# A change to a kernel

A Trainium2 kernel in raw Bass. Each change is traced through the code before it is run; then its result is given, and at the end why.

## The inputs

From the reference program:

~~~python
kernel_name = 'mk_adj_ffn_d1_adj_r2_1af256'
~~~

The reference program's inputs, by name, type and shape:

~~~text
x: float32 [8192, 128]
adj: float32 [8192, 8192]
L0_gnn_gcn_w: float32 [128, 128]
L0_gnn_gcn_b: float32 [128]
L0_gnn_ln_g: float32 [128]
L0_gnn_ln_b: float32 [128]
L0_gnn_w_in: float32 [128, 512]
L0_gnn_conv_w: float32 [256, 4]
L0_gnn_conv_b: float32 [256]
L0_gnn_w_xp: float32 [256, 40]
L0_gnn_w_dt: float32 [8, 256]
L0_gnn_b_dt: float32 [256]
L0_gnn_A_log: float32 [256, 16]
L0_gnn_D_skip: float32 [256]
L0_gnn_w_out: float32 [256, 128]
L0_ffn_W1: float32 [128, 512]
L0_ffn_b1: float32 [512]
L0_ffn_Wg: float32 [512, 8]
L0_ffn_bg: float32 [8]
L0_ffn_Wd: float32 [8, 512, 128]
L0_ffn_bd: float32 [8, 128]
~~~

## The kernel

This version passes the check below. Parts that the changes do not touch are left out, as marked.

~~~python
from contextlib import ExitStack
import concourse.bass as bass
from concourse import mybir
P = 128
T = 512
SLOTS = 16
GROUP = 2
RING = 4
BC_RING = 4
EPS = 1e-5
TAPS = 4
EXPERTS = 8
PICKS = 4
FLUSH = 5
REC = 2 * P + 2
OUT_SLOTS = (0, 10, 11, 12)
EVEN = (2,) * SLOTS
SHARE = (3, 3, 2, 3, 2, 2, 2, 1, 2, 2, 0, 3, 2, 3, 0, 2)
MAIN = {-2: EVEN, -1: (0, 1, 1, 0, 0, 1, 0, 0, 5, 1, 0, 1, 1, 1, 1, 0),
        0: (0, 0, 0, 0, 0, 0, 0, 3, 2, 2, 3, 2, 2, 3, 3, 3),
        1: (0, 0, 0, 2, 2, 2, 2, 2, 2, 2, 2, 2, 2, 2, 2, 2),
        2: (0, 0, 2, 2, 2, 2, 2, 2, 2, 2, 2, 2, 2, 2, 2, 2),
        3: (0, 3, 2, 2, 2, 2, 2, 2, 2, 2, 2, 2, 2, 2, 2, 3)}
LEAD = {0: (4, 3, 3, 3, 3, 3), 1: (4, 3, 2), 2: (3, 3), 3: (4,)}
FRONT = {0: (7, 7, 7, 7, 8, 8, 9, 10, 11, 12, 12, 13, 14, 15, 15, 15),
# ... lines 26 to 28 left out
ALU = mybir.AluOpType
ACT = mybir.ActivationFunctionType
# ... lines 31 to 34 left out
AX = mybir.AxisListType.X
BASE = 1 << 20
EXP_LN_SET = "natural_log_exp_and_others"
COLS = {}
# ... lines 39 to 43 left out
NCOLS = _at
def gnn_mamba_moe(nc, x_rows, x_cols, adj, vecs, consts, sel, gcn_w, w_in, w_xp, w_dt, w_out, W1, Wg, Wd, bd, out):
    J = x_rows.shape[1]
    N = x_cols.shape[1]
    TILES = N // T
    GROUPS = J // GROUP
    BLOCKS = T // P
    BATCHES = TILES - 4
    SPACE = EXPERTS * 2048
    assert TILES % 2 == 0 and TILES >= 6 and GROUPS % RING == 0 and GROUP * GROUPS == J
    with ExitStack() as ctx:
        def sb(name, shape, dt=F32):
            return ctx.enter_context(nc.sbuf_tensor(name, shape, dt))
        def bank(name, n=1):
            return ctx.enter_context(nc.psum_tensor(name, [P, n, T], F32))
# ... lines 59 to 85 left out
        bc_dram = nc.dram_tensor("bc_dram", (2, SLOTS, 2, T), F32)
# ... lines 87 to 94 left out
        H = sb("H", [P, 4, T])
# ... lines 96 to 105 left out
        bins = nc.dram_tensor("bins", (SPACE + EXPERTS * P, REC), F32)
        wd_rows = nc.dram_tensor("wd_rows", (EXPERTS, P, 4 * P + P // 2), F32)
        bd_parts = sb("bd_parts", [EXPERTS, 3, P], BF16)
        rec = sb("rec", [P, 2, BLOCKS, REC])
        xn_rows, x1_rows = rec[:, :, :, 0:P], rec[:, :, :, P:2 * P]
# ... lines 111 to 132 left out
        out_at = sb("out_at", [P, 2, PICKS], U32)
        got = sb("got", [P, 2, PICKS, REC])
# ... lines 135 to 137 left out
        o_sb = sb("o_sb", [P, 2, PICKS, P])
        late_ = nodes[:].rearrange("p j d -> p (j d)")
        def carve(first, n):
            return late_[:, first:first + n]
# ... lines 142 to 156 left out
        ps_e = bank("ps_e", 2)
        x_flat = x_rows.rearrange("p j c -> (p j) c")
        def vec(name, j=0, n=1):
            first = COLS[name][0] + j
            return vec_sb[:, first:first + n]
        def scratch(e, n):
            return (hidden, h_c)[e].rearrange("p a b n -> p (a b n)")[:, 0:n * P].rearrange("p (j d) -> p j d", d=P)
        def h_bank(k):
            return (ps_e[:, 0], ps_e[:, 1], ps_y[:, 0], ps_f[:, 1])[k]
        def lane_of(f):
            return ((front_a, H3, ps_f), (bt_sb, H2, ps_e))[f % 2]
        def rows_of(f):
            return (got[:, 0], got[:, 1], got_late[:, 0], got_late[:, 1], got[:, 0])[f]
        def experts_of(f):
            return (wd_ring[:, 0], wd_ring[:, 1], wd_late, wd_ring[:, 0], wd_ring[:, 1])[f]
        def dense_bank(n):
            return (ps_adj[:, 0], inject[:, 0], inject[:, 1], ps_y[:, 0])[n]
        def over_halves(ap):
            return ap.unsqueeze(1).broadcast_to([P, 2, T])
        def over_experts(ap):
            return ap.unsqueeze(2).broadcast_to([P, BLOCKS, EXPERTS])
        def over_picks(ap):
            return ap.unsqueeze(2).broadcast_to([P, EXPERTS, PICKS])
        def over_turns(ap):
            return ap.rearrange("p e m -> p (e m)").unsqueeze(1).broadcast_to([P, PICKS, EXPERTS * PICKS])
        def cells(ap):
            return ap.rearrange("p b c -> p (b c)")
        def over_blocks(ap):
            return ap.unsqueeze(1).broadcast_to([P, BLOCKS, EXPERTS])
        PER = {}
        def sem(name, per=1):
            s = ctx.enter_context(nc.semaphore(name))
            PER[name] = per
            return s
# ... lines 191 to 207 left out
        rows_ready, low_ready, rows_out = sem("rows_ready"), sem("low_ready"), sem("rows_out", 16)
        bc_in = [sem(f"bc_in{k}", 16 * SLOTS // BC_RING) for k in range(BC_RING)]
        dt_done, abs_ready, relu_ready, exp_ready, soft_ready, dt_ready, dtu_ready = (
            sem("dt_done", 2), sem("abs_ready", 2), sem("relu_ready", 2), sem("exp_ready", 2), sem("soft_ready", 2),
            sem("dt_ready"), sem("dtu_ready"))
        decay_ready, inject_ready, scan_ready = (
            sem("decay_ready", SLOTS), sem("inject_ready", SLOTS), sem("scan_ready", SLOTS))
        hc_ready, state_ready, y_step = sem("hc_ready", SLOTS), sem("state_ready", SLOTS), sem("y_step", SLOTS)
        y_ready, wout_done, x_in, x1_ready = sem("y_ready"), sem("wout_done"), sem("x_in", 16), sem("x1_ready")
        stat_step = sem("stat_step", 2 * BLOCKS + 1)
        mean_step, shift_ready = sem("mean_step", 3), sem("shift_ready")
        ln2_ready, rstd2_ready, xn_ready = sem("ln2_ready"), sem("rstd2_ready"), sem("xn_ready", BLOCKS)
        id_step = sem("id_step")
        xt_done, xt_ready = sem("xt_done"), sem("xt_ready")
        h_done, h_ready, logit_done = sem("h_done", 4), sem("h_ready", 4), sem("logit_done")
        gate_step, expo_ready, rank_done = sem("gate_step", 7), sem("expo_ready"), sem("rank_done")
        dest_step, scat_in = sem("dest_step", 5), sem("scat_in", 16 * BLOCKS)
        ctrl_step, flush_step = sem("ctrl_step", 10), sem("flush_step", 15)
        row_in, wd_in, out_in = ([sem(f"{n}{r}", 8 * PICKS) for r in range(2)] for n in ("row_in", "wd_in", "out_in"))
        bt_done, bt_ready = sem("bt_done"), sem("bt_ready")
        bh_done, bh_ready, by_done = sem("bh_done", 4), sem("bh_ready", 4), sem("by_done", PICKS)
        o_ready = sem("o_ready", PICKS + 1)
        row_late, wd_late_in = [sem(f"row_late{f}") for f in range(FLUSH)], [sem(f"wd_late{f}") for f in range(FLUSH)]
        dense_in, coef_ready, coef_t_done, coef_t_ready = (
            sem("dense_in"), sem("coef_ready"), sem("coef_t_done"), sem("coef_t_ready"))
        base_done, unit_done, sum_step, last_out = sem("base_done"), sem("unit_done"), sem("sum_step"), sem("last_out")
        class Count:
            def __init__(self, eng, i):
                self.eng, self.i = eng, i
            def value(self, s, d, n):
                v = (self.i + d) * PER[s.name] + n
                return v if v > 0 else None
            def landed(self, pair, d, r):
                self.wait(pair[r], d, 16 * PICKS - 8 * PICKS * r)
            def wait(self, s, d, n):
                v = self.value(s, d, n)
                if v is not None:
                    self.eng.wait_ge(s, v)
        def stages(i):
            live = lambda k: 0 <= k < TILES
            return dict(adjacency=live(i + 2), front=live(i + 1), mamba=live(i), ffn=live(i - 1), scatter=live(i - 2),
                        batch=0 <= i - 4 < BATCHES, late=0 <= i - 5 < BATCHES)
        def bodies(eng, body):
            for i in range(-2, TILES):
                body(i, i % 2, **stages(i))
        def by_scalar(i):
            return 5 <= i < TILES - 1
        def by_vector(eng, i):
            return Count(eng, i if i < 5 else i - (TILES - 6))
        def groups_at(i, s):
            found, tile = [], i + 1
            for table in (LEAD, MAIN):
                counts = table.get(i, () if table is LEAD else SHARE)
                if 0 <= tile < TILES and counts:
                    first = GROUPS - sum(counts) if table is LEAD else 0
                    at = first + sum(counts[:s])
                    found += [(tile, g) for g in range(at, at + (counts[s] if s < len(counts) else 0))]
                tile += 1
            return found
        def next_state(s, mamba, front):
            if s + 1 < SLOTS:
                return ((0, s + 1),) if mamba else ()
            return ((1, 0),) if front else ()
        block = ctx.enter_context(nc.Block())
        @block.sync
        def _(sp):
            def small_weights():
                sp.wait_ge(pad_ready, 1)
                for dst, src in ((vec_sb[:], vecs), (const_sb[:], consts), (gcn_sb[:], gcn_w), (win_sb[:], w_in),
                                 (wxp_sb[:], w_xp), (wdt_sb[:], w_dt[0:40]), (wout_sb[:], w_out), (w1_sb[:], W1), (wg_sb[:, :, 0:EXPERTS], Wg),
                                 (H[0:EXPERTS, 0, 0:P], bd[0:EXPERTS, 0])):
                    sp.dma_start(dst, src).then_inc(weights_in, 16)
            def expert_row(e):
                sp.dma_start(wd_rows.ap()[e, :, 0:4 * P].rearrange("p (k c) -> p k c", k=4), Wd[:, :, e]
                             ).then_inc(table_in, 16)
                sp.dma_start(wd_rows.ap()[e, :, 4 * P:], bd[0:1, 1, 0:P // 2].broadcast_to([P, P // 2])
                             ).then_inc(table_in, 16)
            def fill_first_blocks():
                sp.dma_start(bins.ap()[0:EXPERTS * P].rearrange("(p n) c -> p (n c)", p=P),
                             nodes[:].rearrange("p j d -> p (j d)")[:, 0:EXPERTS * REC]).then_inc(zero_in, 16)
            def fill_behind_tails():
                sp.wait_ge(tail_step, 2)
                for e in range(EXPERTS):
                    first = sp.value_load(tail_at[0:1, e:e + 1], min_val=0, max_val=SPACE - 1)
                    sp.dma_start(bins.ap()[bass.ds(first, P, EXPERTS)], spare).then_inc(swept, 16)
            def load_rows(dst, slot, done):
                for j in range(PICKS):
                    first = sp.value_load(row_at[0:1, slot, j:j + 1], min_val=0, max_val=SPACE - EXPERTS * (P - 1) - 1)
                    sp.dma_start(dst[:, j], bins.ap()[bass.ds(first, P, EXPERTS)]).then_inc(done, 16)
            def load_experts(dst, slot, done):
                for j in range(PICKS):
                    e = sp.value_load(owner[0:1, slot, j:j + 1], min_val=0, max_val=EXPERTS - 1)
                    sp.dma_start(dst[:, j], wd_rows.ap()[bass.ds(e, 1)].rearrange("a p n -> p (a n)")
                                 ).then_inc(done, 16)
            def body(i, p, adjacency, front, mamba, ffn, scatter, batch, late):
                c = Count(sp, i)
                q = 1 - p
                if i == TILES - 2:
                    sp.wait_ge(adj_used, GROUPS * TILES)
                    sp.dma_start(wd_dense, Wd).then_inc(dense_in, 16)
                    sp.dma_start(bd_cells, bd[0:BLOCKS * EXPERTS].rearrange("p b c -> p (b c)")).then_inc(dense_in, 16)
                for s in range(SLOTS):
                    for tile, g in groups_at(i, s):
                        dma = sp.dma_start(ring[:, g % RING], adj[tile, g])
                        used = tile * GROUPS + g - RING + 1
                        if used > 0:
                            dma.wait_op(adj_used, used, "sem-ge")
                        dma.then_inc(ring_in[g % RING], 16)
                        if (tile, g) == (0, RING - 1):
                            small_weights()
                    if i == 1 and s == 0:
                        fill_first_blocks()
                    if i == 3 and s % 2 == 0:
                        expert_row(s // 2)
                    if s == 0 and i == 4:
                        sp.wait_ge(table_in, 16 * 2 * EXPERTS)
                        sp.wait_ge(part_step, 6)
                        sp.dma_start(wd_rows.ap()[:, 0:3, 4 * P:],
                                     bd_parts[:].bitcast(F32)).then_inc(part_in, 16)
                    if s == 9 and batch:
                        sp.wait_ge(zero_in, 16)
                        c.wait(ctrl_step, -4, 10)
                        c.wait(scat_in, -2, 16 * BLOCKS)
                        c.wait(o_ready, -6, PICKS + 1)
                        load_rows(got[:, p], p, row_in[p])
                    if s == 10 and batch:
                        sp.wait_ge(part_in, 16)
                        c.wait(by_done, -6, PICKS)
                        load_experts(wd_ring[:, p], p, wd_in[p])
                    if s == 13 and i == TILES - 1:
                        fill_behind_tails()
                        c.wait(scat_in, -1, 16 * BLOCKS)
                        sp.wait_ge(swept, 16 * EXPERTS)
                        late_rows(0)
                        c.wait(o_ready, -4, PICKS + 1)
                        late_rows(1)
                        late_experts(0, -2)
                        late_experts(1, -2)
                        late_rows(2)
                        late_experts(2, None)
                    if s == (8 if ffn and not front else SLOTS - 1) and mamba:
                        used = c.value(x1_ready, 0, 0)
                        dma = sp.dma_start(x_tile[:], x_flat[i * T:(i + 1) * T, :].rearrange("(b p) c -> p b c", p=P))
                        if used is not None:
                            dma.wait_op(x1_ready, used, "sem-ge")
                        dma.then_inc(x_in, 16)
            def late_rows(f):
                sp.wait_ge(flush_step, 15 * f + 15)
                load_rows(rows_of(f), 2 + f, row_late[f])
            def late_experts(f, d):
                if d is not None:
                    Count(sp, BATCHES + f).wait(by_done, d, PICKS)
                load_experts(experts_of(f), 2 + f, wd_late_in[f])
            bodies(sp, body)
            late_rows(3)
            late_experts(3, -3)
            sp.wait_ge(o_ready, (BATCHES + 1) * (PICKS + 1))
            late_rows(4)
            late_experts(4, -3)
            sp.wait_ge(sum_step, 1 + 9 * BLOCKS)
            sp.dma_start(out[(TILES - 1) * T:, :].rearrange("(b p) c -> p b c", p=P), sums).then_inc(last_out, 16)
            for r in range(2):
                sp.wait_ge(out_in[r], 16 * PICKS * ((BATCHES + FLUSH + 1 - r) // 2))
            sp.wait_ge(last_out, 16)
        @block.gpsimd
        def _(pool):
            def constant(dst, pattern, base, lanes):
                nc.gpsimd.iota(dst, pattern, base=base, channel_multiplier=lanes,
                               allow_small_or_imprecise_dtypes=True).then_inc(start_c, 1)
            constant(lane[:], [[0, 1]], 0, 1)
            constant(need[:], [[0, 1]], BASE + EXPERTS, EXPERTS)
            constant(offset[:], [[0, EXPERTS], [EXPERTS * P, PICKS]], 0, 0)
            constant(head[:], [[1, EXPERTS]], 0, 0)
            constant(bt_sb[:, 0:P], [[1, P]], 0, 0)
            for q in range(2):
                constant(id_col[:, q], [[P, BLOCKS]], q * T - 2 * T, 1)
            def scatter_rows(q, b):
                nc.gpsimd.indirect_dma_start(
                    out=bins.ap(), out_offset=bass.IndirectOffsetOnAxis(ap=dest[:, b:b + 1], axis=0),
                    in_=rec[:, q, b], in_offset=None).then_inc(scat_in, 16)
            def scatter_out(r, j):
                nc.gpsimd.indirect_dma_start(
                    out=out, out_offset=bass.IndirectOffsetOnAxis(ap=out_at[:, r, j:j + 1], axis=0),
                    in_=o_sb[:, r, j], in_offset=None, bounds_check=N - 1, oob_is_err=False).then_inc(out_in[r], 16)
            def body(i, p, adjacency, front, mamba, ffn, scatter, batch, late):
                c = Count(pool, i)
                q = 1 - p
                fast = ffn and not front
                out_slots = (0, 3, 4, 5) if fast else OUT_SLOTS
                for s in range(SLOTS):
                    if late and s in out_slots:
                        c.wait(o_ready, -5, PICKS + 1)
                    if scatter and s == 1:
                        if i == 2:
                            pool.wait_ge(zero_in, 16)
                        c.wait(dest_step, -2, 5)
                        c.wait(xn_ready, -2, BLOCKS)
                        c.wait(id_step, -2, 1)
                    if fast and s in (6, 7):
                        c.wait(dest_step, -1, 5)
                        c.wait(xn_ready, -1, BLOCKS)
                        c.wait(id_step, -1, 1)
                        for b in (2 * s - 12, 2 * s - 11):
                            scatter_rows(q, b)
                    if mamba:
                        c.wait(scan_ready, 0, s + 1)
                        for d, t in next_state(s, mamba, front):
                            c.wait(inject_ready, d, t + 1)
                        c.wait(y_step, 0, s - 1)
                        nc.gpsimd.tensor_tensor(h_c[:, s % 2], hidden[:, s % 2],
                                                over_halves(bc_ring[:, s % BC_RING, 1]), ALU.mult
                                                ).then_inc(hc_ready, 1)
                    if late and s in out_slots:
                        scatter_out(q, out_slots.index(s))
                    if scatter and s in ((1, 2) if fast else (1, 2, 3, 4)):
                        for b in (2 * s - 2, 2 * s - 1) if fast else (s - 1,):
                            scatter_rows(p, b)
                    if fast and s in (10, 11):
                        c.wait(o_ready, -4, PICKS + 1)
                        for j in (2 * s - 20, 2 * s - 19):
                            scatter_out(p, j)
            bodies(pool, body)
            def store_rows(f):
                k = BATCHES + f
                Count(pool, k).wait(o_ready, 0, PICKS + 1)
                for j in range(PICKS):
                    scatter_out(k % 2, j)
            for f in range(FLUSH):
                store_rows(f)
        @block.scalar
        def _(act):
            part = J // 8
            for e in range(8):
                rows = slice(e * part, (e + 1) * part)
                act.dma_start(nodes[:, rows], x_rows[:, rows]).then_inc(node_in[e], 16)
            act.preload_act_table_set(EXP_LN_SET)
            for e in range(9):
                if e < 8:
                    act.wait_ge(node_cen, e + 1)
                    if e >= 2:
                        act.wait_ge(node_var, e - 1)
                    nc.scalar.activation(scratch(e % 2, part), nodes[:, e * part:(e + 1) * part],
                                         ACT.Square).then_inc(node_sq, 1)
                if e:
                    act.wait_ge(node_var, e)
                    rstd = row_rstd[:, (e - 1) * part:e * part]
                    nc.scalar.activation(rstd, rstd, ACT.Ln, bias=eps_col[:, 0:1], scale=1.0 / P).then_inc(node_ln, 1)
                    act.wait_ge(node_ln, e)
                    nc.scalar.activation(rstd, rstd, ACT.Exp, scale=-0.5).then_inc(node_rstd, 1)
            act.wait_ge(weights_in, 16 * 10)
            nc.scalar.activation(negA[:].rearrange("p a b -> p (a b)"), vec("A_log", 0, 32), ACT.Exp
# ... lines 459 to 463 left out
            def row_stats(i, q):
                c, own = Count(act, i), Count(act, i - 5)
                c.wait(x1_ready, -1, 1)
                c.wait(scat_in, -3, 16 * BLOCKS)
                for b in range(BLOCKS):
# ... lines 469 to 481 left out
                c.wait(ln2_ready, -1, 1)
                nc.scalar.activation(rstd2[:], rstd2[:], ACT.Exp, scale=-0.5).then_inc(rstd2_ready, 1)
            def logit_columns(c, front):
                c.wait(part_logits, -1, 1)
                if front:
                    c.wait(hn_ready, 1, 1)
                nc.scalar.activation(front_b[:], ps_y[:, 0], ACT.Identity, bias=bg_col[:, 0:1]).then_inc(cols_ready, 1)
            def body(i, p, adjacency, front, mamba, ffn, scatter, batch, late):
                c = Count(act, i)
# ... lines 491 to 493 left out
                def keep_state(s):
                    for d, t, live in ((0, s - 1, mamba), (-1, SLOTS - 1, ffn)):
                        if live and (t >= 0 if d == 0 else s == 0):
                            c.wait(scan_ready, d, t + 1)
                            nc.scalar.copy(state[:, :, t:t + 1], hidden[:, t % 2, :, T - 1:T]).then_inc(state_ready, 1)
                def exp_decay(s):
                    for d, t in next_state(s, mamba, front):
                        c.wait(dt_ready, d, 1)
                        c.wait(scan_ready, d, t - 1)
                        for h in range(2):
                            exp = nc.scalar.activation(decay[:, t % 2, h], dt_sb[:, p if d == 0 else q, h], ACT.Exp,
                                                       scale=negA[:, h, t:t + 1])
                        exp.then_inc(decay_ready, 1)
                def fetch_rows(s):
                    for d, t in ((0, s + 2), (1, s + 2 - SLOTS)):
                        if (mamba if d == 0 else front) and 0 <= t < SLOTS:
                            if t == 0:
                                c.wait(rows_out, d, 16)
                            c.wait(hc_ready, d, t - BC_RING + 1)
                            act.dma_start(bc_ring[:, t % BC_RING],
                                          bc_dram.ap()[p if d == 0 else q, t:t + 1].broadcast_to([P, 2, T])
                                          ).then_inc(bc_in[t % BC_RING], 16)
                for s in range(SLOTS):
# ... lines 517 to 533 left out
                    if front and s == f[3]:
                        c.wait(var_done, 1, 1)
                        nc.scalar.activation(front_b[:], ps_f[:, 1], ACT.Ln, bias=eps_col[:, 0:1]).then_inc(ln_ready, 1)
                        c.wait(ln_ready, 1, 1)
                        nc.scalar.activation(front_b[:], front_b[:], ACT.Exp, scale=-0.5).then_inc(rstd_ready, 1)
                    if by_scalar(i) and s == 4:
                        exp_decay(s)
                        row_stats(i, q)
                    if ffn and not by_scalar(i) and s == (2 if fast else 4):
# ... lines 543 to 545 left out
                        c.wait(ln2_ready, -1, 1)
                        nc.scalar.activation(rstd2[:], rstd2[:], ACT.Exp, scale=-0.5).then_inc(rstd2_ready, 1)
                    if ffn and s == (2 if fast else 5):
                        if by_scalar(i):
# ... lines 550 to 552 left out
                        for b in range(BLOCKS):
                            nc.scalar.activation(xn_rows[:, q, b], x1_rows[:, q, b], ACT.Identity,
                                                 bias=shift[:, b:b + 1], scale=rstd2[:, b:b + 1]).then_inc(xn_ready, 1)
                    if ffn and s == (3 if fast else 6):
                        c.wait(xt_done, -1, 1)
# ... lines 558 to 595 left out
                    if front and s == f[9]:
# ... lines 597 to 601 left out
                        c.wait(rows_ready, 1, 1)
                        act.dma_start(bc_dram.ap()[q].rearrange("s h n -> h s n"), rows_sb[:]).then_inc(rows_out, 16)
                    if ffn and fast and s == 5:
                        logit_columns(c, front)
                    if batch and s == (5 if fast else 10):
                        c.wait(bt_done, -4, 1)
                        c.wait(bh_done, -5, 4)
                        nc.scalar.copy(bt_sb[:], ps_e[:, 0]).then_inc(bt_ready, 1)
                    if front and s == f[11]:
                        c.wait(wout_done, 0, 0)
# ... lines 612 to 619 left out
                    if front and s == f[12]:
                        for h in range(2):
                            c.wait(abs_ready, 1, h + 1)
                            nc.scalar.activation(soft[:, h], soft[:, h], ACT.Exp, scale=-1.0).then_inc(exp_ready, 1)
                        for h in range(2):
                            c.wait(exp_ready, 1, h + 1)
                            nc.scalar.activation(soft[:, h], soft[:, h], ACT.Ln, bias=1.0).then_inc(soft_ready, 1)
                    if ffn and s == (6 if fast else 13):
                        c.wait(gate_step, -1, 2)
                        nc.scalar.activation(expo[:], logit[:], ACT.Exp).then_inc(expo_ready, 1)
                    if batch and s in ((6, 7) if fast else (11, 13)):
                        if s == (6 if fast else 11):
                            c.wait(by_done, -5, PICKS)
                        for k in (0, 1) if s in (6, 11) else (2, 3):
                            c.wait(bh_done, -4, k + 1)
                            nc.scalar.activation(H2[:, k], ps_e[:, 1 - k % 2], ACT.Gelu, bias=vec("b1", k)
                                                 ).then_inc(bh_ready, 1)
                        act.preload_act_table_set(EXP_LN_SET)
                    if not ahead and not middle and not (by_scalar(i) and s == 4):
                        exp_decay(s)
                    if ffn and not fast and s == 10:
                        logit_columns(c, front)
                    if fast and s == 9:
                        columns(0)
                    if fast and s == 10:
                        gelu(0, (0, 1))
                        act.preload_act_table_set(EXP_LN_SET)
                    if fast and s == 11:
                        columns(1)
                        gelu(0, (2, 3))
                        act.preload_act_table_set(EXP_LN_SET)
                    if fast and s in (12, 13):
                        gelu(1, (0, 1) if s == 12 else (2, 3))
                        act.preload_act_table_set(EXP_LN_SET)
                    if fast and s == 15:
                        columns(2)
                        gelu(2, (0, 1))
                        gelu(2, (2, 3))
            def columns(f):
                c = Count(act, BATCHES + f)
                cols, _, bank = lane_of(f)
                c.wait(bt_done, 0, 1)
                c.wait(bh_done, -2, 4)
                nc.scalar.copy(cols[:], bank[:, 0]).then_inc(bt_ready, 1)
            def gelu(f, ks):
                c = Count(act, BATCHES + f)
                _, hid, bank = lane_of(f)
                c.wait(by_done, -2, PICKS)
                for k in ks:
                    c.wait(bh_done, 0, k + 1)
                    nc.scalar.activation(hid[:, k], bank[:, 1 - k % 2], ACT.Gelu, bias=vec("b1", k)
                                         ).then_inc(bh_ready, 1)
            bodies(act, body)
            c = Count(act, TILES)
            by_vector(act, TILES).wait(stat_step, -1, 2 * BLOCKS)
            nc.scalar.activation(rstd2[:], moments[:, :, 1], ACT.Ln, bias=eps_col[:, 0:1]).then_inc(ln2_ready, 1)
            c.wait(ln2_ready, -1, 1)
            nc.scalar.activation(rstd2[:], rstd2[:], ACT.Exp, scale=-0.5).then_inc(rstd2_ready, 1)
            by_vector(act, TILES).wait(stat_step, -1, 2 * BLOCKS + 1)
            for b in range(BLOCKS):
                nc.scalar.activation(xn_rows[:, 1, b], x1_rows[:, 1, b], ACT.Identity,
                                     bias=shift[:, b:b + 1], scale=rstd2[:, b:b + 1]).then_inc(xn_ready, 1)
            c.wait(xt_done, -1, 1)
            nc.scalar.copy(xn_cols, ps_y[:, 0]).then_inc(xt_ready, 1)
# ... lines 684 to 698 left out
        def _(dve):
# ... lines 700 to 706 left out
            nc.vector.tensor_copy(tail[:], head[:]).then_inc(start_v, 1)
            nc.vector.tensor_scalar(head[:], head[:], -1.0, float(BASE), ALU.mult, ALU.add).then_inc(start_v, 1)
            part = J // 8
            def rows(ap, e):
                return ap[:, e * part:(e + 1) * part].unsqueeze(2).broadcast_to([P, part, P])
            for e in range(10):
                if e < 8:
# ... lines 714 to 717 left out
                    nc.vector.scalar_tensor_tensor(out=block_, in0=rows(row_sum, e), scalar=-1.0 / P, in1=block_,
                                                   op0=ALU.mult, op1=ALU.add).then_inc(node_cen, 1)
                if 1 <= e < 9:
                    dve.wait_ge(node_sq, e)
# ... lines 722 to 746 left out
            def control(c, d, r, flush):
                mark = flush_step if flush else ctrl_step
                def after(n):
                    if flush:
                        dve.wait_ge(flush_step, 15 * d + n)
                    else:
                        c.wait(ctrl_step, d, n)
                least = float(BASE + EXPERTS * (1 if flush else P))
                nc.vector.tensor_tensor(cand[:], over_picks(head[:]), offset[:], ALU.subtract).then_inc(mark, 1)
                after(1)
                nc.vector.tensor_tensor(has[:], cand[:], over_picks(tail[:]), ALU.add).then_inc(mark, 1)
                after(2)
                nc.vector.scalar_tensor_tensor(out=key[:], in0=has[:], scalar=least, in1=cand[:],
# ... lines 760 to 762 left out
                after(4)
                nc.vector.tensor_scalar(left[:], key[:], best[:, PICKS - 1:PICKS], None, ALU.is_ge).then_inc(mark, 1)
                nc.vector.tensor_scalar(row_at[:, r], best[:, 0:PICKS], -1.0, float(BASE), ALU.mult, ALU.add
                                        ).then_inc(mark, 1)
# ... lines 767 to 772 left out
                nc.vector.scalar_tensor_tensor(out=head[:], in0=taken[:], scalar=float(-EXPERTS * P), in1=head[:],
                                               op0=ALU.mult, op1=ALU.add).then_inc(mark, 1)
                nc.vector.tensor_scalar(row_at[:, r], row_at[:, r], SPACE - 1, None, ALU.bitwise_and
                                        ).then_inc(mark, 1)
                if flush:
# ... lines 778 to 786 left out
                    nc.vector.tensor_scalar(absent[:, r - 2], first_f[:], need[:, 0:1], float(1 << 30), ALU.is_lt,
                                            ALU.mult).then_inc(mark, 1)
            def finish(c, d, r, rows, bank, f=None):
                c.landed(out_in, d - 2, r)
                if f is None:
                    nc.vector.tensor_copy(out_at[:, r], rows[:, :, REC - 1]).then_inc(o_ready, 1)
                else:
                    nc.vector.tensor_tensor(out_at[:, r], rows[:, :, REC - 1], absent[:, f], ALU.max
                                            ).then_inc(o_ready, 1)
                c.wait(by_done, d, PICKS)
                for j in range(PICKS):
                    nc.vector.scalar_tensor_tensor(out=o_sb[:, r, j], in0=bank[:, j * P:(j + 1) * P],
                                                   scalar=rows[:, j, 2 * P:2 * P + 1], in1=rows[:, j, P:2 * P],
                                                   op0=ALU.mult, op1=ALU.add).then_inc(o_ready, 1)
            def choose(f):
                dve.wait_ge(flush_step, 15 * f)
                control(None, f, 2 + f, True)
            def finish_late(f):
                dve.wait_ge(row_late[f], 16 * PICKS)
                finish(Count(dve, BATCHES + f), 0, (BATCHES + f) % 2, rows_of(f), lane_of(f)[2][:, 1], f)
            def destinations(c, d):
                c.wait(rank_done, d, 1)
                c.wait(scat_in, d - 1, 16 * BLOCKS)
                counts = ps_y[:, 0, 0:BLOCKS * EXPERTS].rearrange("p (b e) -> p b e", b=BLOCKS)
                nc.vector.tensor_tensor(place[:], counts, over_blocks(tail[:]), ALU.add).then_inc(dest_step, 1)
                c.wait(dest_step, d, 1)
                nc.vector.tensor_tensor(place[:], place[:], pick_bf[:], ALU.mult).then_inc(dest_step, 1)
                c.wait(dest_step, d, 2)
                with nc.allow_low_precision(reason="one whole number and zeros are added"):
                    nc.vector.reduce_sum(dest[:], place[:], AX).then_inc(dest_step, 1)
                c.wait(dest_step, d, 3)
                nc.vector.tensor_scalar(dest[:], dest[:], SPACE - 1, None, ALU.bitwise_and
                                        ).then_inc(dest_step, 1)
                nc.vector.tensor_tensor(tail[:], ps_y[:, 0, BLOCKS * EXPERTS:(BLOCKS + 1) * EXPERTS], tail[:],
                                        ALU.add).then_inc(dest_step, 1)
            def residual(c, q):
                c.wait(wout_done, -1, 1)
                c.wait(x_in, -1, 16)
                c.wait(scat_in, -3, 16 * BLOCKS)
                nc.vector.tensor_tensor(x1_rows[:, q], ps_y[:, 0].rearrange("p (b c) -> p b c", b=BLOCKS),
                                        x_tile[:], ALU.add).then_inc(x1_ready, 1)
                if by_scalar(c.i):
                    nc.vector.tensor_scalar_add(id_col[:, q], id_col[:, q], float(2 * T)).then_inc(id_step, 1)
                    return
                c.wait(x1_ready, -1, 1)
                for b in range(BLOCKS):
                    nc.vector.bn_stats(stats[:, b], x1_rows[:, q, b]).then_inc(stat_step, 1)
                by_vector(dve, c.i).wait(stat_step, -1, BLOCKS)
                nc.vector.tensor_scalar_add(id_col[:, q], id_col[:, q], float(2 * T)).then_inc(id_step, 1)
                for b in range(BLOCKS):
                    nc.vector.bn_aggr(moments[:, b], stats[:, b]).then_inc(stat_step, 1)
            def norm_shift(c):
                c.wait(rstd2_ready, -1, 1)
                c.wait(xn_ready, -2, BLOCKS)
                if by_scalar(c.i):
                    nc.vector.tensor_tensor(shift[:], neg_mean[:], rstd2[:], ALU.mult).then_inc(shift_ready, 1)
                    return
                nc.vector.scalar_tensor_tensor(out=shift[:], in0=moments[:, :, 0], scalar=-1.0, in1=rstd2[:],
                                               op0=ALU.mult, op1=ALU.mult).then_inc(stat_step, 1)
            def gated(c, q):
                t = SLOTS - 1
                c.wait(hc_ready, -1, t + 1)
                c.wait(y_step, -1, t)
                nc.vector.tensor_tensor(y_sum[:], y_sum[:], h_c[:, t % 2], ALU.add).then_inc(y_step, 1)
                c.wait(y_step, -1, SLOTS)
                nc.vector.tensor_tensor(y_gated[:], y_sum[:], z_sb[:, q], ALU.mult).then_inc(y_ready, 1)
            def logits_below_max(c):
                c.wait(logit_done, -1, 1)
                c.wait(gate_step, -1, 0)
                sums_of = ps_y[:, 0, 0:BLOCKS * EXPERTS].rearrange("p (b e) -> p b e", b=BLOCKS)
                nc.vector.reduce_max(top[:, 0], sums_of, AX).then_inc(gate_step, 1)
                c.wait(gate_step, -1, 1)
                nc.vector.tensor_tensor(logit[:], sums_of, over_experts(top[:, 0]), ALU.subtract
                                        ).then_inc(gate_step, 1)
# ... lines 861 to 875 left out
            def body(i, p, adjacency, front, mamba, ffn, scatter, batch, late):
# ... lines 877 to 880 left out
                for s in range(SLOTS):
# ... lines 882 to 910 left out
                    if front and s == f[13]:
                        c.wait(soft_ready, 1, 2)
                        c.wait(relu_ready, 1, 2)
                        nc.vector.tensor_tensor(dt_sb[:, q], dt_sb[:, q], soft[:], ALU.add).then_inc(dt_ready, 1)
                    if ffn and s == 0:
                        gated(c, q)
                    if mamba and s == 1:
# ... lines 918 to 920 left out
                        for h in range(2):
                            step = nc.vector.scalar_tensor_tensor(
                                out=y_sum[:, h], in0=u_sb[:, h], scalar=vec("D", h), in1=h_c[:, 0, h],
                                op0=ALU.mult, op1=ALU.add)
                        step.then_inc(y_step, 1)
                    if mamba and s > 1:
                        c.wait(hc_ready, 0, s)
                        c.wait(y_step, 0, s - 1)
                        nc.vector.tensor_tensor(y_sum[:], y_sum[:], h_c[:, (s - 1) % 2], ALU.add).then_inc(y_step, 1)
                    if front and s == f[7]:
                        for k in range(1, TAPS):
                            for h in range(2):
# ... lines 933 to 936 left out
                                nc.vector.scalar_tensor_tensor(
                                    out=u_sb[:, h], in0=conv_in[:, h, k:k + T], scalar=vec("conv_w", TAPS * h + k),
                                    in1=u_sb[:, h], op0=ALU.mult, op1=ALU.add).then_inc(conv_step, 1)
                    if fast and s == 1 or by_scalar(i) and s == 4:
                        norm_shift(c)
                    if ffn and s == (5 if fast else 12):
                        logits_below_max(c)
                    if ffn and not fast and s == 14:
                        probability(c, q)
                    if fast and s == 6:
                        destinations(c, -1)
                        c.wait(dest_step, -1, 5)
                        nc.vector.tensor_copy(tail_at[:], tail[:]).then_inc(tail_step, 1)
                        c.wait(ctrl_step, -4, 10)
                        dve.wait_ge(tail_step, 1)
                        nc.vector.tensor_scalar(tail_at[:], tail_at[:], SPACE - 1, None, ALU.bitwise_and
                                                ).then_inc(tail_step, 1)
                        choose(0)
                    if fast and s == 8:
                        choose(1)
                    if fast and s == 13:
                        finish_late(0)
                    if fast and s == 11:
                        choose(2)
                    if batch and s == (9 if fast else 15):
                        c.landed(row_in, -4, p)
                        finish(c, -4, p, got[:, p], ps_e[:, 1])
                    if front and s == f[15]:
                        c.wait(inject_ready, 0, SLOTS)
                        c.wait(dt_ready, 1, 1)
                        c.wait(u_ready, 1, 1)
                        nc.vector.tensor_tensor(dtu_sb[:], dt_sb[:, q], u_sb[:], ALU.mult
                                                ).then_inc(dtu_ready, 1)
                    for d, t in next_state(s, mamba, front):
                        c.wait(dtu_ready, d, 1)
                        c.wait(bc_in[t % BC_RING], d, 16 * (t // BC_RING + 1))
                        c.wait(scan_ready, d, t)
                        nc.vector.tensor_tensor(inject[:], dtu_sb[:], over_halves(bc_ring[:, t % BC_RING, 0]),
                                                ALU.mult).then_inc(inject_ready, 1)
            bodies(dve, body)
            def combine(u):
                b, half = u // 2, u % 2
                dve.wait_ge(unit_done, u + 1)
                for n in range(4):
                    e = 4 * half + n
                    at = 1 + 9 * b + e
                    dve.wait_ge(sum_step, max(at - 1, 1))
                    src, w = dense_bank(u % 3)[:, n * P:(n + 1) * P], coef[:, b, e:e + 1]
                    if e == 1:
                        step = nc.vector.tensor_scalar_mul(odd_sum, src, w)
                    else:
                        acc = odd_sum if e % 2 else sums[:, b]
                        step = nc.vector.scalar_tensor_tensor(out=acc, in0=src, scalar=w, in1=acc,
                                                              op0=ALU.mult, op1=ALU.add)
                    step.then_inc(sum_step, 1)
                if half:
                    dve.wait_ge(sum_step, 1 + 9 * b + 8)
                    nc.vector.tensor_tensor(sums[:, b], sums[:, b], odd_sum, ALU.add).then_inc(sum_step, 1)
            c = Count(dve, TILES)
            gated(c, 1)
            finish_late(1)
# ... lines 998 to 1016 left out
        def _(pe):
            def product(dst, pairs):
                for n, (stationary, moving) in enumerate(pairs):
                    last = nc.tensor.matmul(dst, stationary, moving, start=(n == 0), stop=(n == len(pairs) - 1))
                return last
            def bias_product():
                pe.wait_ge(weights_in, 16 * 10)
                for k in range(4):
                    last = nc.tensor.matmul(ps_y[:, 0, k:k + 1], win_sb[:, k], vec("ln_b"), start=True, stop=True)
                last.then_inc(start_p, 1)
            def transpose(rows, bank):
                for j in range(PICKS):
                    last = nc.tensor.transpose(bank[:, j * P:(j + 1) * P], rows[:, j, 0:P], ident)
                last.then_inc(bt_done, 1)
            def experts(hid, weights, bank):
                for j in range(PICKS):
                    product(bank[:, j * P:(j + 1) * P],
                            [(hid[:, k, j * P:(j + 1) * P], weights[:, j, k * P:(k + 1) * P]) for k in range(4)]
                            + [(ones[:], weights[:, j, 4 * P:].bitcast(BF16))]).then_inc(by_done, 1)
            def rank():
                flat = cells(pick_bf[:])
                n = BLOCKS * EXPERTS
                nc.tensor.matmul(ps_y[:, 0, 0:n], tri[:], flat, start=True, stop=False)
                for b in range(1, BLOCKS):
                    nc.tensor.matmul(ps_y[:, 0, b * EXPERTS:n], ones[:], flat[:, 0:n - b * EXPERTS],
                                     start=False, stop=(b == BLOCKS - 1))
                product(ps_y[:, 0, n:n + EXPERTS], [(ones[:], pick_bf[:, b]) for b in range(BLOCKS)]
                        ).then_inc(rank_done, 1)
            def residual_product():
                for b in range(BLOCKS):
                    last = product(ps_y[:, 0, b * P:(b + 1) * P],
                                   [(y_gated[:, h, b * P:(b + 1) * P], wout_sb[:, h]) for h in range(2)])
                last.then_inc(wout_done, 1)
            def token_columns(q):
                for b in range(BLOCKS):
                    last = nc.tensor.transpose(ps_y[:, 0, b * P:(b + 1) * P], xn_rows[:, q, b], ident)
                last.then_inc(xt_done, 1)
            def logit_parts():
                for k in range(4):
                    last = product(ps_y[P // 4 * k:P // 4 * (k + 1), 0], [(wg_sb[:, k], H[:, k])])
                last.then_inc(part_logits, 1)
            def logits():
                for b in range(BLOCKS):
                    last = product(ps_y[:, 0, b * EXPERTS:(b + 1) * EXPERTS],
                                   [(front_b[:, b * P:(b + 1) * P], fold[:])])
                last.then_inc(logit_done, 1)
            def logit_parts_of(c):
                c.wait(h_ready, -1, 4)
                logit_parts()
            def body(i, p, adjacency, front, mamba, ffn, scatter, batch, late):
                c = Count(pe, i)
                q = 1 - p
                fast = ffn and not front
                f = FRONT.get(i, range(SLOTS))
                for s in range(SLOTS):
# ... lines 1072 to 1115 left out
                    if ffn and s == (4 if fast else 7):
                        c.wait(xt_ready, -1, 1)
                        c.wait(bh_ready, -5, 4)
                        c.wait(o_ready, -5, PICKS + 1)
                        for k in range(4):
                            if k == 3:
# ... lines 1122 to 1146 left out
                    if batch and s in ((6, 7) if fast else (10, 12)):
                        first = s in (6, 10)
                        if first:
                            c.wait(bt_ready, -4, 1)
                            c.wait(o_ready, -5, PICKS + 1)
                        for k in (0, 1) if first else (2, 3):
                            if not first:
                                c.wait(bh_ready, -4, k - 1)
                            product(ps_e[:, 1 - k % 2], [(w1_sb[:, k], bt_sb[:])]).then_inc(bh_done, 1)
                    if fast and s == 6:
                        c.wait(gate_step, -1, 7)
# ... lines 1158 to 1178 left out
            def columns(f):
                c = Count(pe, BATCHES + f)
                pe.wait_ge(row_late[f], 16 * PICKS)
                c.wait(bh_ready, -2, 4)
                c.wait(o_ready, -2, PICKS + 1)
                transpose(rows_of(f), lane_of(f)[2][:, 0])
            def hidden_units(f, ks):
                c = Count(pe, BATCHES + f)
                cols, _, bank = lane_of(f)
                c.wait(bt_ready, 0, 1)
                for k in ks:
                    if k > 1:
                        c.wait(bh_ready, 0, k - 1)
                    product(bank[:, 1 - k % 2], [(w1_sb[:, k], cols[:])]).then_inc(bh_done, 1)
            def expert(f):
                Count(pe, BATCHES + f).wait(bh_ready, 0, 4)
                pe.wait_ge(wd_late_in[f], 16 * PICKS)
                experts(lane_of(f)[1], experts_of(f), lane_of(f)[2][:, 1])
            def unit(u):
                b, half = u // 2, u % 2
                if u >= 3:
                    v = u - 3
                    pe.wait_ge(sum_step, 1 + 9 * (v // 2) + 4 * (v % 2) + 4)
                product(dense_bank(u % 3), [(H[:, k, b * P:(b + 1) * P],
                                             wd_dense[:, k, 4 * half:4 * half + 4].rearrange("p e c -> p (e c)"))
                                            for k in range(4)]).then_inc(unit_done, 1)
# ... lines 1205 to 1239 left out
def kernel(**inputs):
# ... lines 1241 to 1246 left out
    N, D = x.shape
    J = N // P
    def halves(v):
        return v.reshape(2, P, -1).transpose(1, 0, 2)
# ... lines 1251 to 1263 left out
    sel = np.tile(np.eye(32), (3, 1)).astype(ml_dtypes.bfloat16)
# ... lines 1265 to 1286 left out
    args = [nc.dram_tensor(k, v.shape, mybir.dt.from_np(v.dtype), kind="ExternalInput").ap()
            for k, v in arrays.items()]
    out = nc.dram_tensor("out", (N, D), F32, kind="ExternalOutput").ap()
# ... lines 1290 to 1293 left out
~~~

## The check

Each version is built for the chip and then run in the instruction-level simulator with its race detector on. The run must end, and the outputs must be finite and agree with the reference within bounds. A version can fail by a data race, a semaphore race, a deadlock, NaN or inf, wrong values, a read of memory that it has not written, or a refusal by the build. The simulator fills memory that was never written with NaN and refuses most reads of bytes that still belong to an earlier tile.

## Change 1, to the kernel above

~~~diff
--- before.py
+++ after.py
@@ -226,7 +226,7 @@
         row_in, wd_in, out_in = ([sem(f"{n}{r}", 8 * PICKS) for r in range(2)] for n in ("row_in", "wd_in", "out_in"))
         bt_done, bt_ready = sem("bt_done"), sem("bt_ready")
         bh_done, bh_ready, by_done = sem("bh_done", 4), sem("bh_ready", 4), sem("by_done", PICKS)
-        o_ready = sem("o_ready", PICKS + 1)
+        o_ready, x1_out = sem("o_ready", PICKS + 1), sem("x1_out", 16)
         row_late, wd_late_in = [sem(f"row_late{f}") for f in range(FLUSH)], [sem(f"wd_late{f}") for f in range(FLUSH)]
         dense_in, coef_ready, coef_t_done, coef_t_ready = (
             sem("dense_in"), sem("coef_ready"), sem("coef_t_done"), sem("coef_t_ready"))
@@ -324,6 +324,10 @@
                         sp.wait_ge(part_step, 6)
                         sp.dma_start(wd_rows.ap()[:, 0:3, 4 * P:],
                                      bd_parts[:].bitcast(F32)).then_inc(part_in, 16)
+                    if s == 6 and ffn:
+                        c.wait(x1_ready, -1, 1)
+                        sp.dma_start(out[(i - 1) * T:i * T, :].rearrange("(b p) c -> p b c", p=P), x1_rows[:, q]
+                                     ).then_inc(x1_out, 16)
                     if s == 9 and batch:
                         sp.wait_ge(zero_in, 16)
                         c.wait(ctrl_step, -4, 10)
@@ -369,6 +373,7 @@
             for r in range(2):
                 sp.wait_ge(out_in[r], 16 * PICKS * ((BATCHES + FLUSH + 1 - r) // 2))
             sp.wait_ge(last_out, 16)
+            sp.wait_ge(x1_out, 16 * (TILES - 1))
         @block.gpsimd
         def _(pool):
             def constant(dst, pattern, base, lanes):
@@ -385,6 +390,10 @@
                 nc.gpsimd.indirect_dma_start(
                     out=bins.ap(), out_offset=bass.IndirectOffsetOnAxis(ap=dest[:, b:b + 1], axis=0),
                     in_=rec[:, q, b], in_offset=None).then_inc(scat_in, 16)
+            def add_to_out(r, j):
+                nc.gpsimd.indirect_dma_start(
+                    out=out, out_offset=bass.IndirectOffsetOnAxis(ap=out_at[:, r, j:j + 1], axis=0),
+                    in_=o_sb[:, r, j], in_offset=None, compute_op=ALU.add).then_inc(out_in[r], 16)
             def scatter_out(r, j):
                 nc.gpsimd.indirect_dma_start(
                     out=out, out_offset=bass.IndirectOffsetOnAxis(ap=out_at[:, r, j:j + 1], axis=0),
@@ -418,12 +427,14 @@
                                                 over_halves(bc_ring[:, s % BC_RING, 1]), ALU.mult
                                                 ).then_inc(hc_ready, 1)
                     if late and s in out_slots:
-                        scatter_out(q, out_slots.index(s))
+                        c.wait(x1_out, -3, 16)
+                        add_to_out(q, out_slots.index(s))
                     if scatter and s in ((1, 2) if fast else (1, 2, 3, 4)):
                         for b in (2 * s - 2, 2 * s - 1) if fast else (s - 1,):
                             scatter_rows(p, b)
                     if fast and s in (10, 11):
                         c.wait(o_ready, -4, PICKS + 1)
+                        c.wait(x1_out, -1, 16)
                         for j in (2 * s - 20, 2 * s - 19):
                             scatter_out(p, j)
             bodies(pool, body)
@@ -639,6 +650,13 @@
                         exp_decay(s)
                     if ffn and not fast and s == 10:
                         logit_columns(c, front)
+                    if batch and not fast and s == 15:
+                        c.landed(row_in, -4, p)
+                        c.landed(out_in, -6, p)
+                        for j in range(PICKS):
+                            c.wait(by_done, -4, j + 1)
+                            nc.scalar.activation(o_sb[:, p, j], ps_e[:, 1, j * P:(j + 1) * P], ACT.Identity,
+                                                 scale=got[:, p, j, 2 * P:2 * P + 1]).then_inc(o_ready, 1)
                     if fast and s == 9:
                         columns(0)
                     if fast and s == 10:
@@ -823,6 +841,7 @@
                 c.wait(wout_done, -1, 1)
                 c.wait(x_in, -1, 16)
                 c.wait(scat_in, -3, 16 * BLOCKS)
+                c.wait(x1_out, -3, 16)
                 nc.vector.tensor_tensor(x1_rows[:, q], ps_y[:, 0].rearrange("p (b c) -> p b c", b=BLOCKS),
                                         x_tile[:], ALU.add).then_inc(x1_ready, 1)
                 if by_scalar(c.i):
@@ -958,9 +977,13 @@
                         finish_late(0)
                     if fast and s == 11:
                         choose(2)
-                    if batch and s == (9 if fast else 15):
+                    if batch and fast and s == 9:
                         c.landed(row_in, -4, p)
                         finish(c, -4, p, got[:, p], ps_e[:, 1])
+                    if batch and not fast and s == 15:
+                        c.landed(row_in, -4, p)
+                        c.landed(out_in, -6, p)
+                        nc.vector.tensor_copy(out_at[:, p], got[:, p, :, REC - 1]).then_inc(o_ready, 1)
                     if front and s == f[15]:
                         c.wait(inject_ready, 0, SLOTS)
                         c.wait(dt_ready, 1, 1)
~~~

### Trace

1. The hunks, in order.
- `x1_out = sem("x1_out", 16)`: one new semaphore, counted 16 per tile.
- SP, `s == 6 and ffn`: waits `x1_ready`, stores `x1_rows[:, q]` to rows (i-1)T..iT of `out`, increments `x1_out` by 16.
- SP tail: waits `x1_out` at 16*(TILES-1).
- Pool: new `add_to_out`, an indirect accumulate from `o_sb` into `out` with no `bounds_check` argument. Late slots wait `x1_out, -3` and use it. Fast slots wait `x1_out, -1` and keep `scatter_out`.
- Scalar: at `batch and not fast and s == 15`, four activations from `ps_e[:, 1]` into `o_sb[:, p, j]`, each incrementing `o_ready`.
- DVE `residual`: new wait `x1_out, -3, 16`.
- DVE at s == 15: only the `out_at` copy remains when not fast; the full `finish` stays when fast.

2. SP store, counts. `ffn` is live for i = 1..TILES-1, so tiles 0..TILES-2 are stored, which is TILES-1 DMAs. The tail value 16*(TILES-1) agrees. The last tile's rows come from `sums`, so no row of `out` lacks a writer. The source `x1_rows[:, q]` is [P, BLOCKS, P] and the destination view is `"(b p) c -> p b c"`, which matches.

3. Can the missing `bounds_check` argument hurt? `absent` is applied only in `finish` with `f`, that is in the flush batches, and those keep `scatter_out`. For ordinary batches `least` is BASE + EXPERTS*P, so only full blocks qualify. At batch 0 (i = 4), `scat_in, -2` covers tiles 0..2, which is 1536 rows. Eight partial blocks hold at most 8*127 = 1016, so at least 520 rows lie in full blocks, hence at least 5 blocks against 4 picks. Each later batch takes 512 rows and gains 512. If each token goes to one expert, as `pick_bf` with "one whole number and zeros are added" indicates, every index is a real and distinct row. This closes.

4. Is the accumulate legal and ordered? The Trainium skill allows accumulate during DMA only on the GpSimd path, which is used, and wants indices unique within one DMA, which step 3 gives. The late add at i is batch i-5, loaded at i-1 after scatters of tiles 0..i-3. Its wait is (i-3)*16+16 = 16(i-2), meant to cover x1 stores of tiles 0..i-3, so the intended count is right. The fast wait is 16*i, the total of all stores issued; no further DMA can fill that one, so it is sound. The flush stores follow it on Pool.

5. Can a wait on `x1_out` be met by the wrong DMA? Run it.
- i = 1, s = 6: SP stores tile 0.
- i = 2: `residual` value is (2-3)*16+16 = 0, so `value` returns None and no wait is issued. `x1_ready` of tile 1 follows, and SP at s = 6 stores tile 1. Between the two stores SP waits only on `x1_ready` and the `adj_used` waits of the ring; none is on `x1_out`.
- i = 3: `residual` waits `x1_out` >= 16, meaning tile 0 has landed, so that `x1_rows[:, 0]` may be overwritten with tile 2.

Pool's first wait comes with `late` at i = 5, and the fast one is in the last iteration. So no wait on `x1_out` orders tile 0's landing before the issue of tile 1's store. If both DMAs can be in flight on one semaphore, 16 can be reached by part of tile 0's sixteen increments plus part of tile 1's. The Trainium skill's DMA page names this case: two DMAs in flight sharing one semaphore let a wait pass early, and completion is not FIFO per issuing engine. SP issue order alone does not close it.

6. Does it heal in a middle trip? At i = 6, `residual` waits 64 for tiles 0..3. Tile 4's store was issued at i = 5 after `residual` at i = 5 waited 48, which covers only tiles 0..2. No wait on `x1_out` keeps tiles 3 and 4 apart. Pool at i = 6 waits the same 64. `x1_out` is one semaphore, whereas `row_in`, `wd_in` and `out_in` are each split by parity and `ring_in` by slot. The suspicion stands.

7. `o_ready` now has two producers. Waits printed are at multiples of PICKS+1 = 5. Can DVE's `out_at` increment of batch k+1 come before Scalar's four of batch k? Pool in that iteration does `c.wait(o_ready, -5, PICKS + 1)` at slot 0 before its `hc_ready`, and DVE's `y_sum` steps wait `hc_ready` before s = 15. That orders it. PE's `c.wait(o_ready, -5, PICKS + 1)` before the products into `ps_e[:, 1]` does the same for Scalar. Closed.

8. Scalar's read of `ps_e[:, 1]`. `finish` had `c.wait(by_done, d, PICKS)` before any read. Now the wait is `by_done, -4, j + 1`. `experts` issues pick j+1 straight after pick j, with `.then_inc(by_done, 1)` per pick and no wait between. At i = 4, when pick 0 is done, Scalar reads columns 0..127 of the bank while PE writes columns 128..255 of it, on all 128 partitions. The Trainium skill's PSUM page says two engines on one bank and quadrant collide even at disjoint columns, so this is a real fault, a bank conflict first possible at i = 4, s = 15.

9. Remaining operands. The activation's `scale=got[:, p, j, 2 * P:2 * P + 1]` is a [P, 1] pointer, loaded before by `row_in`. The output is SBUF fp32. `out_in, -6` is waited by both engines before `o_sb` and `out_at` are rewritten. Parts of the Scalar and PE `body` are left out; the findings do not rest on them.

10. Deadlock at SP s = 6: `x1_ready` of tile i-1 is consumed by `row_stats` on Scalar at s = 4, so it is due early in the iteration. No cycle is visible in the printed lines.

11. Weighing. Two points remain: the suspicion that `x1_out` is shared by two unordered stores, met at the DVE wait of i = 3, and the per-pick read of a bank still being written, met at i = 4. The first, if it holds, is a property of the ordering, whatever the timing, and comes an iteration earlier. The forecast is a semaphore race, with the PSUM bank conflict the close alternative.

Verdict before the run: it fails with a semaphore race (chance of passing: 6 in 100).

### Result

The version failed with a data race.

~~~text
PsumBankConflict: PSUM bank conflict (core 0): Activation READ(ps_e) and the earlier PE WRITE(ps_e) both use PSUM bank 7, partitions 0-31, and nothing orders them: the earlier instruction is PE instruction #662 and engine Activation is only synchronized with PE instructions through #647.
Prior Instruction I-14158 :  PE Matmult out=[dt.float32@ps_e_set+896:[[1024, 128], [1, 128]]] in=[dt.bfloat16@wd_ring_set+4480:[[9216, 128], [1, 128]], dt.bfloat16@ones_set:[[128, 128], [1, 128]]] start_tensor_calc=False stop_tensor_calc=True tile_size=(128, 128) tile_position=(0, 0)  update:S[by_done]++1
Current Instruction I-5463 : ACT Activation wait:S[by_done]>=1 out=[dt.float32@o_sb_set:[[1024, 128], [1, 128]]] in=[dt.float32@ps_e_set+512:[[1024, 128], [1, 128]], 0, dt.float32@got_set+256:[[2064, 128], [1, 1]], 0] func=ActivationFunctionType.Identity  update:S[o_ready]++1
~~~

## Trying a fix

Step 8 found this: Activation, released at `by_done` >= 1 (PE #647), reads pick 0 while #662, pick 3, writes bank 7. The repair must count all `PICKS` before any read. For steps 5 and 6's shared `x1_out`, each store also waits for its predecessor.

~~~diff
--- before.py
+++ after.py
@@ -326,4 +326,5 @@
                                      bd_parts[:].bitcast(F32)).then_inc(part_in, 16)
                     if s == 6 and ffn:
+                        c.wait(x1_out, -2, 16)
                         c.wait(x1_ready, -1, 1)
                         sp.dma_start(out[(i - 1) * T:i * T, :].rearrange("(b p) c -> p b c", p=P), x1_rows[:, q]
@@ -654,6 +655,6 @@
                         c.landed(row_in, -4, p)
                         c.landed(out_in, -6, p)
+                        c.wait(by_done, -4, PICKS)
                         for j in range(PICKS):
-                            c.wait(by_done, -4, j + 1)
                             nc.scalar.activation(o_sb[:, p, j], ps_e[:, 1, j * P:(j + 1) * P], ACT.Identity,
                                                  scale=got[:, p, j, 2 * P:2 * P + 1]).then_inc(o_ready, 1)
~~~

All four picks are complete before Scalar's first read, and PE's later writes already wait for five `o_ready` counts. The new SP wait is 16*(i-1), none at i = 1, so later increments of `x1_out` follow the counted ones. It counts only issued stores, so it closes no cycle. The remaining risk is the accumulate into `out`, which starts at i = 5, after the point where the failed run stopped. A pass is more likely. Chance of passing: 79 in 100.

The patched version passed the check.

The run confirms that the patched version passes the check, accumulates into `out` from i = 5 included; it was not run on a chip. Waiting for all `PICKS` cures the bank conflict and gives up reading one pick while PE writes the next. The first hunk makes each store counted by `x1_out` wait for its predecessor; its need for the check is not proven.

## Why change 1 failed

The rule is the one that step 8 takes from the PSUM page: accesses of two engines to one bank and quadrant must be ordered, disjoint columns or not. In the passing kernel `finish` held `c.wait(by_done, d, PICKS)` before any read of the bank; the change dropped it on this path. PE's `c.wait(o_ready, -5, PICKS + 1)` guards the next batch's products.

By that page a chip would be harmed: an overlapping read raises `PSUM_COLLISION` and mostly returns wrong data (not run).

The trace in hindsight. Step 8 found the reported fault; step 11 ranked it second. It put first the claim of steps 5 and 6, that `c.wait(x1_out, -3, 16)` can be met by two stores in flight, and forecast a semaphore race at i = 3. The failing run reached the read of i = 4 without such a report, so the forecast went wrong.

The patched version has `c.wait(x1_out, -2, 16)` before each store after the first.

Step 10 is inexact: `row_stats` runs only where `by_scalar(i)` holds; elsewhere `residual` itself waits on `x1_ready`.

To carry over. When a read of a PSUM bank is split into pieces behind per-piece semaphore counts, check that every write to that bank and quadrant is ordered against each read, since disjoint columns do not separate two engines. A DMA hazard known for the chip is not by itself a forecast of what the checker reports.
